# A change to a kernel

A Trainium2 kernel in raw Bass. Each change is traced through the code before it is run; then its result is given, and at the end why.

## The inputs

From the reference program:

~~~python
kernel_name = 'mk_gnn_preln_d2_gnn_r16_1deaf7'
~~~

The reference program's inputs, by name, type and shape:

~~~text
x: float32 [6250, 256]
src: int32 [100000]
dst: int32 [100000]
L0_gnn_Wp1: float32 [256, 256]
L0_gnn_bp1: float32 [256]
L0_gnn_Wm1: float32 [256, 512]
L0_gnn_bm1: float32 [256]
L0_gnn_Wm2: float32 [256, 512]
L0_gnn_bm2: float32 [256]
L0_gnn_Wm3: float32 [256, 512]
L0_gnn_bm3: float32 [256]
L0_gnn_ln2_g: float32 [256]
L0_gnn_ln2_b: float32 [256]
L0_gnn_ln3_g: float32 [256]
L0_gnn_ln3_b: float32 [256]
L1_gnn_Wq: float32 [256, 256]
L1_gnn_bq: float32 [256]
L1_gnn_Wk: float32 [256, 256]
L1_gnn_bk: float32 [256]
L1_gnn_Wv: float32 [256, 256]
L1_gnn_bv: float32 [256]
L1_gnn_Wo: float32 [256, 256]
L1_gnn_bo: float32 [256]
~~~

## The kernel

This version passes the check below. Parts that the changes do not touch are left out, as marked.

~~~python
from contextlib import ExitStack
import concourse.bass as bass
from concourse import mybir
F32, BF16, I32, I16 = mybir.dt.float32, mybir.dt.bfloat16, mybir.dt.int32, mybir.dt.int16
ALU, ACT, AX = mybir.AluOpType, mybir.ActivationFunctionType, mybir.AxisListType
P = 128
D = 256
KC = D // P
HEADS = 8
HD = D // HEADS
EPS = 1e-5
NEG = -1e30
FAR = 1_000_000.0
ACC = D + HEADS
KV = 2 * D
STATE = ACC + HEADS
SLOT = 4
R = 3
UN = 7
J = 9
UB = 3
W = 1024
COLS = W.bit_length() - 1
LEVELS = COLS + P.bit_length() - 1
NODES = 8192
class Count:
    def __init__(self, sem, start=0):
        self.sem, self.base = sem, start
    def of(self, i, u, per=UN):
        return self.base + (i * per + (u + 1))
    def close(self, n):
        self.base += n
class Chain:
    def __init__(self, eng, sem):
        self.eng, self.sem, self.base = eng, sem, 0
    def inc(self, ins):
        ins.then_inc(self.sem, 1)
        self.base += 1
        return self.base
    def link(self, ins):
        self.eng.wait_ge(self.sem, self.inc(ins))
def staged(eng, steps, un, stages):
    stages = [(delay, stage, rest[0] if rest else steps) for delay, stage, *rest in stages]
    turns = -(-max(delay + count for delay, _, count in stages) // un)
    def turn(i, active):
        for u in range(un):
            started = []
            for delay, stage, count in stages:
                d, uu = divmod(u - delay, un)
                if not active(delay, count, u):
                    continue
                parts = stage(i + d, uu)
                if parts is not None:
                    started.append(parts)
            while started:
                started = [parts for parts in started if next(parts, False) is not False]
    for t in range(turns):
        turn(t, lambda delay, count, u: 0 <= t * un + u - delay < count)
def gnn_kernel(nc, x, src, dst, wp1, bp1, wm1, bm1, wm2, bm2, wm3, bm3, g2, b2, g3, b3,
               wq, bq, wk, bk, wv, bv, wo, bo, out):
    N, E = x.shape[0], src.shape[0]
    NT = -(-N // P)
    NT = -(-NT // UN) * UN
    TAIL = N - (NT - 1) * P
    NB = -(-(-(-E // P)) // J)
    NB = -(-NB // UB) * UB
    CH = NB * J
    LASTE = E - (P - 1) * CH
    EMPTY = P * CH
    PAD = NT * P - 1
    RP = -(-(-(-(E + (SLOT - 1) * N) // SLOT)) // P)
    NBA = -(-(-(-RP // R)) // UB) * UB
    RP = NBA * R
    SL = RP * SLOT
    NOROW = P * RP
# ... lines 76 to 80 left out
    ahist = nc.dram_tensor("ahist", [NOROW + 1, STATE], F32, kind="Internal").ap()
# ... lines 82 to 90 left out
        return bass.AP(tensor=v.tensor, offset=v.offset, ap=[[0, n], [1, v.shape[0]]])
    with ExitStack() as top:
# ... lines 93 to 95 left out
        def sb(stack, name, shape, dt=F32):
            names[name] = names.get(name, 0) + 1
            return stack.enter_context(nc.sbuf_tensor(f"{name}_{names[name]}", shape, dt))
        def sem(name):
            return top.enter_context(nc.semaphore(name))
        X = sb(top, "X", [P, NT, D])
        src_ix = sb(top, "src_ix", [P, CH + 2 * J], I32)
        dst_ix = sb(top, "dst_ix", [P, max(CH + 2 * J, SL + UB * R * SLOT)], I32)
        reset = sb(top, "reset", [P, CH])
        row_reset = sb(top, "row_reset", [P, RP])
        row_node = sb(top, "row_node", [P, RP + UB * R], I32)
        ident = sb(top, "ident", [P, P])
# ... lines 108 to 116 stand in the diff
        stat = sb(top, "stat", [P, UN, 6])
        mv = sb(top, "mv", [P, UN, 2])
        sd = sb(top, "sd", [P, UN])
        rstd = sb(top, "rstd", [P, NT])
        nmr = sb(top, "nmr", [P, NT])
        rows_upto = sb(top, "rows_upto", [P, NT])
# ... lines 123 to 130 stand in the diff
        s_load = sem("s_load")
        s_misc = Count(sem("s_misc"))
        s_misc2 = Count(sem("s_misc2"))
        c_stat, c_sd, c_norm, c_h, c_T, c_hT, c_mm, c_y, c_z, c_out, c_ix = (
# ... lines 135 to 144 left out
        c_eix, c_batch, c_w, c_e = (Count(sem(n)) for n in ("c_eix", "c_batch", "c_w", "c_e"))
        s_held = {"vector": sem("s_held_v"), "pool": sem("s_held_p")}
        s_pe = Count(sem("s_pe"))
        s_dve = Count(sem("s_dve"))
        chain = Chain(nc.vector, sem("chain"))
        def block():
            return nc.Block()
        def ring(stack, name, width=D):
            return sb(stack, name, [P, UN, width])
# ... lines 154 to 166 left out
        ones = sb(top, "ones", [P, P])
        keys_of = {w: nc.dram_tensor(f"keys{w}", [P * w + 2], I32, kind="Internal").ap() for w in (CH, RP)}
        with scope() as st0:
            zrow = sb(st0, "zrow", [1, D + STATE])
            pad2 = sb(st0, "pad2", [1, 2], I32)
            with block() as blk:
# ... lines 173 to 188 left out
                def _(sp):
# ... lines 190 to 194 left out
                    for dest, v in ((src_ix, src), (dst_ix, dst)):
                        sp.dma_start(dest[0:P - 1, 0:CH], v[0:full].rearrange("(p j) -> p j", j=CH)).then_inc(s_load, 16)
                        sp.dma_start(dest[P - 1:P, 0:LASTE], v[full:E].rearrange("(p j) -> p j", p=1)).then_inc(s_load, 16)
                    sp.dma_start(X[0:TAIL, NT - 1, :], x[(NT - 1) * P:N, :]).then_inc(s_load, 16)
                    sp.dma_start(hist[EMPTY:EMPTY + 1, :], zrow[:, 0:D]).then_inc(s_load, 16)
                    sp.dma_start(ahist[NOROW:NOROW + 1, :], zrow[:, D:D + STATE]).then_inc(s_load, 16)
                    for w, keys in keys_of.items():
                        sp.dma_start(keys[0:1].rearrange("(a b) -> a b", a=1), pad2[:, 0:1]).then_inc(s_load, 16)
                        sp.dma_start(keys[P * w + 1:P * w + 2].rearrange("(a b) -> a b", a=1), pad2[:, 1:2]).then_inc(s_load, 16)
# ... lines 204 to 226 stand in the diff
                sp.dma_start(keys[1:P * CH + 1].rearrange("(p j) -> p j", j=CH), self.order[:, 0:CH]).then_inc(s_misc2.sem, 16)
                sp.wait_ge(s_misc2.sem, s_misc2.base + 16)
# ... lines 229 to 234 stand in the diff
                v.wait_ge(s_misc2.sem, s_misc2.base + 32)
                chain.link(v.tensor_copy(nearf[:, :], self.near[:, :]))
# ... lines 237 to 259 stand in the diff
                s_misc2.close(32)
        def norm_stages(v, a, of_y):
            def stats(i, u):
                at = chain.inc(v.bn_stats(stat[:, u, :], of_y(i, u)))
# ... lines 264 to 278 left out
        def project(weights, emit, stores, store_sp, per_out, now, later, begin=None, shuffle=None):
            loaded = s_misc2.base + 16 * len(now)
            with scope() as st, block() as blk:
                h, hT = ring(st, "h"), ring(st, "hT")
# ... lines 283 to 355 left out
        def max_pass(G, side, tiles, marks=None):
# ... lines 357 to 434 left out
            def __init__(self, st, w, bias, from_x, to_x=None):
                self.w, self.bias, self.from_x, self.to_x = w, bias, from_x, to_x
                self.h, self.hT = sb(st, "h", [P, UB, D]), sb(st, "hT", [P, D])
                self.turned, self.product = bank[7][:, 0:D], bank[7][:, D:2 * D]
# ... lines 439 to 475 left out
            def close(self):
                for c in (c_T, c_hT, c_mm, c_keep):
                    c.close(NT)
                if self.from_x:
                    c_h.close(NT)
                else:
                    for b in range(UB):
                        s_tile[b].close(len(range(b, NT, UB)) * 16)
        def is_first(i, b, k=0, first=1):
            return isinstance(i, int) and i * UB + b < first and k == 0
        def times(i, b, per, k=None):
            return i * (UB * per) + (b * per + (per if k is None else k))
# ... lines 488 to 490 left out
                self.half = [sb(st, "half", [P, W // 2]) for _ in range(2)]
                self.other = [wide[:, n * W // 2:(n + 1) * W // 2] for n in range(2)]
                self.swapped = trio[:, 0:W]
                self.perm = sb(st, "perm", [P, 2 * (LEVELS - COLS) - 1, P])
# ... lines 495 to 497 left out
                self.before = sb(st, "before", [NT, P])
# ... lines 499 to 636 left out
        class Degrees:
            KEEP_AT = 4
# ... lines 639 to 696 left out
            def close(self):
                pass
        class Sorting:
            KEEP_AT = 4
            def __init__(self, sort):
                self.sort = sort
# ... lines 703 to 716 left out
            def close(self):
                pass
        class Spread:
            KEEP_AT = 7
            LOOK, FIND, TAKE, BEGIN = 1, 4, 7, 14
            def __init__(self, st, sort):
                self.sort = sort
                self.window, self.ti = (sb(st, n, [P, SL], I32) for n in ("window", "ti"))
                self.a, self.b = (sb(st, n, [P, SL]) for n in ("a", "b"))
                self.c = sort.full[1][:, 0:SL]
                self.moved = sb(st, "moved", [P, W // 2 + SL])
                self.first = sb(st, "first", [P, 1])
                self.own_i, self.own, self.at = sb(st, "own_i", [P, 1], I32), sb(st, "own", [P, 1]), sb(st, "at", [P, 1], I32)
                self.value, self.iota = trio[:, 0:SL], wide[:, 0:SL]
                self.looked, self.found, self.stored, self.taken = (sem("spread_" + n) for n in ("looked", "found", "stored", "taken"))
                self.const0 = const_base[0]
                const_base[0] += 2
                self.need = 0
# ... lines 735 to 836 left out
            def close(self):
                pass
        def divide(v, a, by, quot, rest, ti, tf):
            chain.link(v.tensor_scalar(tf, a, 1.0 / by, None, ALU.mult))
            chain.link(v.tensor_copy(ti, tf))
            chain.link(v.tensor_copy(quot, ti))
            chain.link(v.scalar_tensor_tensor(out=rest, in0=quot, scalar=-float(by), in1=a, op0=ALU.mult, op1=ALU.add))
            for op, bound, step in ((ALU.is_lt, 0.0, -1.0), (ALU.is_ge, float(by), 1.0)):
                chain.link(v.tensor_scalar(tf, rest, bound, step, op, ALU.mult))
                chain.link(v.tensor_tensor(quot, quot, tf, ALU.add))
                chain.link(v.scalar_tensor_tensor(out=rest, in0=tf, scalar=-float(by), in1=rest, op0=ALU.mult, op1=ALU.add))
        class RowNodes:
            def __init__(self, space):
                parts, start = [], 0
                for size in (RP, RP, UN * P, UN * P, UN * RP, 2 * RP):
                    parts.append(space[:, start:start + size])
                    start += size
                self.iota, self.all1, eq, gt, ge, ti = parts
                self.eq, self.gt, self.ge = (x.rearrange("p (u e) -> p u e", u=UN) for x in (eq, gt, ge))
                self.ti = ti.bitcast(I32)
                self.made, self.mm = Count(sem("node_made"), 0), Count(sem("node_mm"), 0)
                self.total = bank[7][:, 0:RP]
                self.const0 = const_base[0]
                const_base[0] += 1
# ... lines 861 to 875 left out
            def tensor(self, pe):
                def count(i, u):
                    pe.wait_ge(self.made.sem, self.made.base + (i * (UN * 3) + (u + 1) * 3))
                    first = isinstance(i, int) and i * UN + u == 0
# ... lines 880 to 883 left out
            def finish(self, v):
                v.wait_ge(self.mm.sem, self.mm.base + NT)
                chain.link(v.tensor_scalar(row_node[:, 0:RP], self.total, float(PAD), None, ALU.min))
        def find_rows(degrees, sort):
# ... lines 888 to 898 stand in the diff
                def _(g):
                    g.affine_select(out=upto, in_=ones[:, :], compare_op=ALU.is_ge, fill=0.0, base=0,
                                    pattern=[[1, P]], channel_multiplier=-1).then_inc(s_const, 1)
                @blk.tensor
                def _(pe):
                    pe.wait_ge(sort.perms, sort.perms_all)
                    pe.wait_ge(s_dve.sem, s_dve.base + 1)
                    pe.matmul(bank[6][:, 0:2 * HIGH], sort.perm[:, LOW.bit_length() - 1, :], sums, start=True, stop=True).then_inc(s_pe.sem, 1)
                    pe.wait_ge(s_const, const0 + 1)
# ... lines 908 to 915 left out
                def _(v):
# ... lines 917 to 933 left out
                    for k, (own, none, dest) in enumerate(((by_dst, EMPTY, node_ix), (rows_own[:, :], NOROW, node_ix2), (by_src, 0, None))):
# ... lines 935 to 937 left out
                        chain.link(v.tensor_tensor(c, c, t, ALU.subtract))
                        chain.link(v.tensor_tensor(c, bank[2 * k][:, 0:NT], c, ALU.add))
                        if dest is None:
                            chain.link(v.tensor_tensor(c, c, by_src, ALU.subtract))
                            continue
# ... lines 943 to 949 stand in the diff
                    chain.link(v.tensor_tensor(has, rows_own[:, :], rows_upto[:, :], ALU.subtract))
                    chain.link(v.scalar_tensor_tensor(out=cum[2], in0=has, scalar=float(SLOT), in1=cum[2], op0=ALU.mult, op1=ALU.add))
                    v.sem_inc(s_dve.sem, 1)
                    divide(v, rows_upto[:, :], RP, end_row[:, :], end_col[:, :], ti, has)
                    v.wait_ge(s_pe.sem, s_pe.base + 3)
                    chain.link(v.tensor_copy(sort.before[:, :], bank[7][0:NT, 0:P]))
                    v.sem_inc(s_dve.sem, 1)
# ... lines 957 to 962 left out
        def carry_max(G):
            last = G[UB - 1][:, J - 1, :]
            with ExitStack() as st, block() as blk:
                scanned = sb(st, "scanned", [P, KC, P])
                found = sb(st, "found", [P, D])
                m0 = s_misc.base
# ... lines 969 to 992 left out
                def _(g):
                    g.wait_ge(s_dve.sem, s_dve.base + 1)
                    g.indirect_dma_start(found[:, :], None, hist, bass.IndirectOffsetOnAxis(fix_ix[:, 0:1], 0),
                                         bounds_check=EMPTY - 1, oob_is_err=False).then_inc(s_misc.sem, 16)
                    g.wait_ge(s_dve.sem, s_dve.base + 3)
                    g.indirect_dma_start(hist, bass.IndirectOffsetOnAxis(fix_ix[:, 0:1], 0), found[:, :], None,
                                         bounds_check=EMPTY - 1, oob_is_err=False).then_inc(s_misc.sem, 16)
# ... lines 1000 to 1003 left out
        def node_gathers(blk, pool, table, width, last, nodes=None):
            @blk.gpsimd
            def _(g):
                if nodes:
                    nodes.pool(g)
                def gather(i, u):
                    g.wait_ge(c_ix.sem, c_ix.of(i, u))
                    g.wait_ge(c_T.sem, c_T.of(i - 1, u))
                    g.indirect_dma_start(pool[:, u, 0:width], None, table, bass.IndirectOffsetOnAxis(nix[:, u:u + 1], 0)).then_inc(s_gat[u].sem, 16)
                staged(g, NT, UN, [(0, gather)])
        def place_ix(v, rows_of):
            def stage(i, u):
                v.wait_ge(s_gat[u].sem, s_gat[u].base + i * 16)
                v.tensor_copy(nix[:, u:u + 1], rows_of[:, bass.ds(i * UN + u, 1)]).then_inc(c_ix.sem, 1)
            return stage
# ... lines 1019 to 1025 stand in the diff
                node_gathers(blk, pool, hist, D, EMPTY, nodes)
                final = c_out if residual else c_z
                store_at = 11 if residual else 7
                def small(u):
                    return bank[2 + TURNED[u]][:, 0:D]
# ... lines 1031 to 1118 left out
                for c in (c_stat, c_sd, c_norm, c_out):
                    c.close(NT)
            for u in range(UN):
                s_gat[u].close(NT // UN * 16)
# ... lines 1123 to 1147 stand in the diff
                    def gather(i, b):
                        g.wait_ge(c_eix.sem, c_eix.base + times(i, b, 2))
                        for r in range(R):
                            g.indirect_dma_start(qs[b][:, r, :], None, qtab, bass.IndirectOffsetOnAxis(ix[:, b, R * SLOT + r:R * SLOT + r + 1], 0)).then_inc(s_query[b], 16)
                        for k in range(R * SLOT):
                            g.indirect_dma_start(kvs[b][:, k, :], None, kvtab, bass.IndirectOffsetOnAxis(ix[:, b, k:k + 1], 0)).then_inc(s_eg[b].sem, 16)
                    staged(g, NBA, UB, [(0, gather)])
# ... lines 1155 to 1163 stand in the diff
                        n = i * UB + b
                        kv, top_m = kvs[b], state[b][:, :, ACC:STATE]
# ... lines 1166 to 1223 stand in the diff
                    def store(i, b):
                        sp.wait_ge(c_batch.sem, c_batch.of(i, b, UB))
                        sp.dma_start(ahist_p[:, bass.ds((i * UB + b) * R, R), :], state[b][:, :, :]).then_inc(s_hs[b].sem, 16)
# ... lines 1227 to 1320 stand in the diff
                h, hT, o, pool = ring(st, "h"), ring(st, "hT"), ring(st, "o"), ring(st, "pool", STATE)
                node_gathers(blk, pool, ahist, STATE, NOROW)
                @blk.vector
                def _(v):
                    def divide(i, u):
                        v.wait_ge(s_gat[u].sem, s_gat[u].base + (i * 16 + 16))
                        at = chain.inc(v.reciprocal(rz[:, u, :], pool[:, u, D:ACC]))
                        yield
                        v.wait_ge(chain.sem, at)
                        v.tensor_tensor(h[:, u, :].rearrange("p (d h) -> p d h", h=HEADS),
                                        pool[:, u, 0:D].rearrange("p (d h) -> p d h", h=HEADS),
                                        rz[:, u, None, :].to_broadcast([P, HD, HEADS]), ALU.mult).then_inc(c_h.sem, 1)
# ... lines 1333 to 1380 left out
        with scope() as l0:
# ... lines 1382 to 1406 left out
            with scope() as g:
                G = [sb(g, f"G{b}", [P, J, D]) for b in range(UB)]
                end_row, end_col = sb(g, "end_row", [P, NT]), sb(g, "end_col", [P, NT])
                sort = Sort(g)
# ... lines 1411 to 1415 left out
                carry_max(G)
                combine(G, U, w_m1b, None, None, True, RowNodes(G[0][:, :, :].rearrange("p k f -> p (k f)").bitcast(BF16)))
                with scope() as c:
                    max_pass(G, Sorting(sort), LayerInput(c, w_m2a, v_m2, False))
                carry_max(G)
# ... lines 1421 to 1427 stand in the diff
        empty = sb(top, "empty", [P, SL])
        with scope() as l1:
            w_q, w_o = sb(l1, "w_q", [P, KC, D]), sb(l1, "w_o", [P, KC, D])
# ... lines 1431 to 1462 left out
            with scope() as a:
                state = [sb(a, f"state{b}", [P, R, STATE]) for b in range(UB)]
# ... lines 1465 to 1490 left out
~~~

## The check

Each version is built for the chip and then run in the instruction-level simulator with its race detector on. The run must end, and the outputs must be finite and agree with the reference within bounds. A version can fail by a data race, a semaphore race, a deadlock, NaN or inf, wrong values, a read of memory that it has not written, or a refusal by the build. The simulator fills memory that was never written with NaN and refuses most reads of bytes that still belong to an earlier tile.

## Change 1, to the kernel above

~~~diff
--- before.py
+++ after.py
@@ -108,9 +108,9 @@
         node_ix = sb(top, "node_ix", [P, NT], I32)
         node_ix2 = sb(top, "node_ix2", [P, NT], I32)
         fix_ix = sb(top, "fix_ix", [P, 1], I32)
-        row_fix_ix = sb(top, "row_fix_ix", [P, 1], I32)
+        row_fix_ix = sb(top, "row_fix_ix", [P, R], I32)
         Rrow = sb(top, "Rrow", [P, P])
-        row_Rrow = sb(top, "row_Rrow", [P, P])
+        row_Rrow = sb(top, "row_Rrow", [P, P * R])
         eps = sb(top, "eps", [P, 1])
         ix = sb(top, "ix", [P, UB, R * SLOT + R], I32)
         nix = sb(top, "nix", [P, UN], I32)
@@ -123,8 +123,8 @@
         rows_own = sb(top, "rows_own", [P, NT])
         trio = top.enter_context(nc.psum_tensor("trio", [P, 3 * 512], F32))
         wide = top.enter_context(nc.psum_tensor("wide", [P, 3 * 512], F32))
-        single = [top.enter_context(nc.psum_tensor(f"bank{n}", [P, 512], F32)) for n in (3, 7)]
-        bank = [t[:, n * 512:(n + 1) * 512] for t in (trio, wide) for n in range(3)] + [t[:, :] for t in single]
+        tail = top.enter_context(nc.psum_tensor("tail", [P, 2 * 512], F32))
+        bank = [t[:, n * 512:(n + 1) * 512] for t in (trio, wide) for n in range(3)] + [tail[:, n * 512:(n + 1) * 512] for n in range(2)]
         bank = bank[0:3] + [bank[6]] + bank[3:6] + [bank[7]]
         s_const = sem("s_const")
         const_base = [11]
@@ -204,23 +204,23 @@
                     sp.wait_ge(s_load, 16 * 12)
             loads = 12
         class Marks:
-            def __init__(self, st, order, CH, reset, fix, passing, space):
-                self.order, self.CH, self.reset, self.fix, self.passing = order, CH, reset, fix, passing
+            def __init__(self, st, order, CH, reset, fix, passing, space, chains=1):
+                self.order, self.CH, self.reset, self.fix, self.passing, self.chains = order, CH, reset, fix, passing, chains
                 parts, start = [], 0
-                for size in (CH + 2, CH + 2, CH + 1, CH, CH):
+                for size in (CH + 2, CH + 2, CH + 1, CH, CH, P * chains):
                     parts.append(space[:, start:start + size])
                     start += size
-                self.near, self.nearf, self.neq, self.jp, self.jpi = parts
+                self.near, self.nearf, self.neq, self.jp, self.jpi, self.flagw = parts
                 self.near, self.jpi = self.near.bitcast(I32), self.jpi.bitcast(I32)
                 self.first_i = sb(st, "first_i", [P, 1], I32)
                 self.firstf = sb(st, "firstf", [P, 1])
-                self.end = sb(st, "end", [P, 1])
-                self.flag = sb(st, "flag", [P, 1])
-                self.flagw = sb(st, "flagw", [P, P])
+                self.end = sb(st, "end", [P, chains])
+                self.flag = sb(st, "flag", [P, chains])
+                self.flagw = self.flagw.rearrange("p (n c) -> p n c", c=chains)
                 self.const0 = const_base[0]
                 const_base[0] += 2
             def pool(self, g):
-                g.iota(self.jpi[:, :], [[1, self.CH]], base=0, channel_multiplier=0).then_inc(s_const, 1)
+                g.iota(self.jpi[:, :], [[1, self.chains], [self.chains, self.CH // self.chains]], base=0, channel_multiplier=0).then_inc(s_const, 1)
                 g.iota(self.first_i[:, :], [[0, 1]], base=0, channel_multiplier=self.CH).then_inc(s_const, 1)
             def sync(self, sp):
                 CH, keys = self.CH, keys_of[self.CH]
@@ -229,6 +229,10 @@
                 sp.dma_start(self.near[:, :], bass.AP(tensor=keys.tensor, offset=keys.offset, ap=[[CH, P], [1, CH + 2]])).then_inc(s_misc2.sem, 16)
             def vector(self, v):
                 CH, jp, nearf, neq, end, flag = self.CH, self.jp, self.nearf, self.neq, self.end, self.flag
+                C = self.chains
+                def chained(ap):
+                    return ap.rearrange("p (c n) -> p c n", c=C)
+                own, fresh = chained(nearf[:, 1:CH + 1]), chained(neq[:, 0:CH])[:, :, 0]
                 v.wait_ge(s_const, self.const0 + 2)
                 chain.inc(v.tensor_copy(jp[:, :], self.jpi[:, :]))
                 chain.inc(v.tensor_copy(self.firstf[:, :], self.first_i[:, :]))
@@ -237,23 +241,25 @@
                 chain.link(v.tensor_tensor(neq[:, :], nearf[:, 0:CH + 1], nearf[:, 1:CH + 2], ALU.not_equal))
                 chain.inc(v.tensor_scalar(self.reset[:, :], neq[:, 0:CH], NEG, None, ALU.mult))
                 chain.link(v.tensor_scalar(jp[:, :], jp[:, :], FAR, None, ALU.add))
-                chain.inc(v.memset(self.reset[:, 0:1], NEG))
+                chain.inc(v.memset(chained(self.reset[:, 0:CH])[:, :, 0], NEG))
                 chain.link(v.scalar_tensor_tensor(out=jp[:, :], in0=neq[:, 1:CH + 1], scalar=-FAR, in1=jp[:, :],
                                                   op0=ALU.mult, op1=ALU.add))
-                chain.inc(v.tensor_tensor(flag[:, :], nearf[:, 1:2], nearf[:, CH:CH + 1], ALU.not_equal))
-                chain.link(v.tensor_reduce(end[:, :], jp[:, :], AX.X, ALU.min))
-                chain.inc(v.tensor_tensor(flag[:, :], flag[:, :], neq[:, 0:1], ALU.max))
-                chain.link(v.scalar_tensor_tensor(out=end[:, :], in0=neq[:, 0:1], scalar=FAR,
+                chain.inc(v.tensor_tensor(flag[:, :], own[:, :, 0], own[:, :, CH // C - 1], ALU.not_equal))
+                chain.link(v.tensor_reduce(end[:, :], chained(jp[:, :]), AX.X, ALU.min))
+                chain.inc(v.tensor_tensor(flag[:, :], flag[:, :], fresh, ALU.max))
+                chain.link(v.scalar_tensor_tensor(out=end[:, :], in0=fresh, scalar=FAR,
                                                   in1=end[:, :], op0=ALU.mult, op1=ALU.add))
-                chain.inc(v.tensor_scalar(self.flagw[:, :], ones[:, :], flag[:, 0:1], None, ALU.mult))
-                chain.link(v.tensor_tensor(end[:, :], end[:, :], self.firstf[:, :], ALU.add))
+                chain.inc(v.tensor_tensor(self.flagw[:, :, :], ident[:, :, None].to_broadcast([P, P, C]),
+                                          flag[:, None, :].to_broadcast([P, P, C]), ALU.mult))
+                chain.link(v.tensor_scalar(end[:, :], end[:, :], self.firstf[:, 0:1], None, ALU.add))
                 chain.link(v.tensor_copy(self.fix[:, :], end[:, :]))
                 v.sem_inc(s_dve.sem, 1)
                 v.wait_ge(s_pe.sem, s_pe.base + 1)
-                chain.link(v.tensor_scalar(self.passing[:, :], bank[3][:, 0:P], NEG, None, ALU.mult))
+                chain.link(v.tensor_scalar(self.passing[:, :], bank[3][:, 0:P * C], NEG, None, ALU.mult))
             def tensor(self, pe):
                 pe.wait_ge(s_dve.sem, s_dve.base + 1)
-                pe.matmul(bank[3][:, 0:P], self.flagw[:, :], ident[:, :], start=True, stop=True).then_inc(s_pe.sem, 1)
+                pe.matmul(bank[3][:, 0:P * self.chains], ones[:, :], self.flagw[:, :, :].rearrange("p n c -> p (n c)"),
+                          start=True, stop=True).then_inc(s_pe.sem, 1)
             def close(self):
                 s_dve.close(1)
                 s_pe.close(1)
@@ -888,11 +894,11 @@
             HIGH, LOW = degrees.HIGH, degrees.LOW
             with ExitStack() as st, block() as blk:
                 space, parts, start = degrees.hot[:, :].bitcast(F32), [], 0
-                for size in [P, 2 * HIGH] + 10 * [NT]:
+                for size in [P, 2 * HIGH] + 14 * [NT]:
                     parts.append(space[:, start:start + size])
                     start += size
                 upto, sums, by_dst, by_src, has, ti, *sets = parts
-                ti, tot, cum = ti.bitcast(I32), sets[0:3], sets[3:6]
+                ti, tot, cum, stepped = ti.bitcast(I32), sets[0:3], sets[3:6], sets[6:10]
                 const0 = const_base[0]
                 const_base[0] += 1
                 @blk.gpsimd
@@ -943,7 +949,14 @@
                         if k:
                             chain.inc(v.tensor_copy(rows_upto[:, :], c))
                         chain.link(v.tensor_scalar(has, own, 0.0, None, ALU.is_gt))
-                        chain.link(v.tensor_scalar(c, c, -1.0 - none, None, ALU.add))
+                        chain.link(v.tensor_scalar(c, c, -1.0, None, ALU.add))
+                        if k:
+                            quot, rest, sub, step = stepped
+                            divide(v, c, RP, quot, rest, ti, sub)
+                            divide(v, rest, NBA, quot, step, ti, sub)
+                            chain.link(v.scalar_tensor_tensor(out=c, in0=step, scalar=R - 1.0, in1=c, op0=ALU.mult, op1=ALU.add))
+                            chain.link(v.scalar_tensor_tensor(out=c, in0=quot, scalar=1.0 - NBA, in1=c, op0=ALU.mult, op1=ALU.add))
+                        chain.link(v.tensor_scalar(c, c, -float(none), None, ALU.add))
                         chain.link(v.tensor_tensor(c, c, has, ALU.mult))
                         chain.link(v.tensor_scalar(c, c, float(none), float(none), ALU.add, ALU.min))
                         chain.link(v.tensor_copy(dest[:, :], c))
@@ -1019,7 +1032,8 @@
         def combine(G, U, w, gain, bias, to_table, beside=None):
             residual = gain is not None
             with scope() as st, block() as blk:
-                hT, o, y, pool = (ring(st, n) for n in ("hT", "o", "y", "pool"))
+                hT, o, pool = (ring(st, n) for n in ("hT", "o", "pool"))
+                y = G[2][:, 0:UN, :]
                 if residual:
                     cur = G[1][:, 0:UN, :]
                 nodes = beside
@@ -1123,25 +1137,26 @@
                 s_cur[u].close(NT // UN * 16 * residual)
                 s_st[u].close(NT // UN * 16 * to_table)
         def attention_pass(st, state, empty):
-            kvs = [sb(st, f"kv{b}", [P, R * SLOT, KV]) for b in range(UB)]
+            kvs = [sb(st, f"kv{b}", [P, SLOT * R, KV]) for b in range(UB)]
             qs = [sb(st, f"q{b}", [P, R, D]) for b in range(UB)]
-            s = sb(st, "s", [P, R, SLOT, HEADS])
+            s = sb(st, "s", [P, SLOT + 1, R, HEADS])
             row_max = sb(st, "row_max", [P, R, HEADS])
-            w = sb(st, "w", [P, UB, R * SLOT + R, HEADS])
-            tmp = sb(st, "tmp", [P, ACC])
-            second = sb(st, "second", [P, R, D])
+            w = sb(st, "w", [P, UB, SLOT + 1, R, HEADS])
             z_row = sb(st, "z_row", [P, R, HEADS])
             c_query = sem("att_query")
             s_query = [sem(f"att_q{b}") for b in range(UB)]
             query = wide[:, 0:R * D].rearrange("p (r f) -> p r f", f=D)
-            wts = [bank[n][:, 0:(R * SLOT + R) * HEADS].rearrange("p (k h) -> p k h", h=HEADS) for n in (3, 6, 7)]
-            PAIRS = R * SLOT // 2
-            even = trio[:, 0:PAIRS * D].rearrange("p (m f) -> p m f", f=D)
-            by_row = even.rearrange("p (r a) f -> p a r f", a=2)
+            wts = [bank[6][:, b * 128:b * 128 + (SLOT + 1) * R * HEADS].rearrange("p (e r h) -> p e r h", r=R, h=HEADS) for b in range(UB)]
+            held = tail[:, 0:R * ACC].rearrange("p (r f) -> p r f", f=ACC)
+            HALF = SLOT * R // 2
+            first = trio[:, 0:HALF * D].rearrange("p (k f) -> p k f", f=D)
             GATHERS = R * SLOT
-            EXPS = R + 1
+            of_slot = dst_ix[:, 0:SL].rearrange("p (r n e) -> p r n e", r=R, e=SLOT)
+            empty_of = empty[:, 0:SL].rearrange("p (r n e) -> p r n e", r=R, e=SLOT)
+            of_row = row_node[:, 0:RP].rearrange("p (r n) -> p r n", r=R)
+            reset_of = row_reset[:, 0:RP].rearrange("p (r n) -> p r n", r=R)
             def heads(ap):
-                return ap.rearrange("p (d h) -> p d h", h=HEADS)
+                return ap.rearrange("p r (d h) -> p r d h", h=HEADS)
             with block() as blk:
                 @blk.gpsimd
                 def _(g):
@@ -1155,9 +1170,10 @@
                 @blk.vector
                 def _(v):
                     def place(b, n):
-                        v.tensor_copy(ix[:, b, 0:R * SLOT], dst_ix[:, bass.ds(n * (R * SLOT), R * SLOT)]).then_inc(c_eix.sem, 1)
-                        v.tensor_copy(ix[:, b, R * SLOT:R * SLOT + R], row_node[:, bass.ds(n * R, R)]).then_inc(c_eix.sem, 1)
-                    chain.link(v.memset(state[UB - 1][:, R - 1, :], 0.0))
+                        if n < NBA:
+                            v.tensor_copy(ix[:, b, 0:R * SLOT].rearrange("p (e r) -> p r e", r=R), of_slot[:, :, n, :]).then_inc(c_eix.sem, 1)
+                            v.tensor_copy(ix[:, b, R * SLOT:R * SLOT + R], of_row[:, :, n]).then_inc(c_eix.sem, 1)
+                    chain.link(v.memset(state[UB - 1][:, :, :], 0.0))
                     for m in range(UB):
                         place(m, m)
                     def score(i, b):
@@ -1166,58 +1182,49 @@
                         v.wait_ge(c_query, times(i, b, 1))
                         v.wait_ge(s_eg[b].sem, s_eg[b].base + (i * (16 * GATHERS) + 16 * GATHERS))
                         v.wait_ge(s_hs[b].sem, s_hs[b].base + i * 16)
-                        keys = kv[:, :, 0:D].rearrange("p (r e) f -> p r e f", e=SLOT)
-                        chain.link(v.tensor_tensor(keys, keys, query[:, :, None, :].to_broadcast([P, R, SLOT, D]), ALU.mult))
-                        chain.link(v.tensor_reduce(s[:, :, :, :].rearrange("p r e h -> p (r e) h"),
+                        keys = kv[:, :, 0:D].rearrange("p (e r) f -> p e r f", r=R)
+                        chain.link(v.tensor_tensor(keys, keys, query[:, None, :, :].to_broadcast([P, SLOT, R, D]), ALU.mult))
+                        scores = s[:, 0:SLOT, :, :]
+                        chain.link(v.tensor_reduce(scores.rearrange("p e r h -> p (e r) h"),
                                                    kv[:, :, 0:D].rearrange("p k (h d) -> p k h d", h=HEADS), AX.X, ALU.add))
-                        flat = s[:, :, :, :].rearrange("p r e h -> p (r e) h")
-                        chain.link(v.tensor_tensor(flat, flat, empty[:, bass.ds(n * (R * SLOT), R * SLOT)][:, :, None]
-                                                   .to_broadcast([P, R * SLOT, HEADS]), ALU.add))
-                        chain.link(v.tensor_reduce(row_max[:, :, :], s[:, :, :, :].rearrange("p r e h -> p r h e"), AX.X, ALU.max))
-                        def before(r):
-                            return top_m[:, r - 1, :] if r else state[(b - 1) % UB][:, R - 1, ACC:STATE]
-                        for r in range(R):
-                            chain.link(v.scalar_tensor_tensor(out=top_m[:, r, :], in0=before(r), scalar=row_reset[:, bass.ds(n * R + r, 1)],
-                                                              in1=row_max[:, r, :], op0=ALU.add, op1=ALU.max))
-                        for r in range(R):
-                            v.scalar_tensor_tensor(out=w[:, b, R * SLOT + r, :], in0=before(r), scalar=row_reset[:, bass.ds(n * R + r, 1)],
-                                                   in1=top_m[:, r, :], op0=ALU.add, op1=ALU.subtract).then_inc(c_w.sem, 1)
-                        v.tensor_tensor(w[:, b, 0:R * SLOT, :].rearrange("p (r e) h -> p r e h", e=SLOT), s[:, :, :, :],
-                                        top_m[:, :, None, :].to_broadcast([P, R, SLOT, HEADS]), ALU.subtract).then_inc(c_w.sem, 1)
-                    def carry_on(i, b):
-                        for r in range(R):
-                            before = state[b][:, r - 1, 0:ACC] if r else state[(b - 1) % UB][:, R - 1, 0:ACC]
-                            chain.link(v.tensor_tensor(heads(tmp[:, :]), heads(before),
-                                                       wts[b][:, R * SLOT + r, None, :].to_broadcast([P, ACC // HEADS, HEADS]), ALU.mult))
-                            chain.inc(v.tensor_tensor(state[b][:, r, 0:D], by_row[:, 0, r, :], tmp[:, 0:D], ALU.add))
-                            chain.link(v.tensor_tensor(state[b][:, r, D:ACC], z_row[:, r, :], tmp[:, D:ACC], ALU.add))
-                        v.sem_inc(c_batch.sem, 1)
+                        chain.inc(v.tensor_tensor(s[:, SLOT, :, :], state[(b - 1) % UB][:, :, ACC:STATE],
+                                                  reset_of[:, :, n:n + 1].to_broadcast([P, R, HEADS]), ALU.add))
+                        chain.link(v.tensor_tensor(scores, scores, empty_of[:, :, n, :].rearrange("p r e -> p e r")[:, :, :, None]
+                                                   .to_broadcast([P, SLOT, R, HEADS]), ALU.add))
+                        chain.link(v.tensor_reduce(row_max[:, :, :], scores.rearrange("p e r h -> p r h e"), AX.X, ALU.max))
+                        chain.link(v.tensor_tensor(top_m, row_max[:, :, :], s[:, SLOT, :, :], ALU.max))
+                        v.tensor_tensor(w[:, b, :, :, :], s[:, :, :, :], top_m[:, None, :, :].to_broadcast([P, SLOT + 1, R, HEADS]),
+                                        ALU.subtract).then_inc(c_w.sem, 1)
                     def weigh(i, b):
                         v.wait_ge(c_e.sem, c_e.of(i, b, UB))
-                        vals = kvs[b][:, :, D:KV].rearrange("p (m a) f -> p a m f", a=2)
-                        by_slot = wts[b][:, 0:R * SLOT, :]
-                        factor = by_slot.rearrange("p (m a) h -> p a m h", a=2)
-                        for a, to in enumerate((even, vals[:, 1, :, :])):
-                            chain.inc(v.tensor_tensor(to.rearrange("p m (d h) -> p m d h", h=HEADS),
-                                                      vals[:, a, :, :].rearrange("p m (d h) -> p m d h", h=HEADS),
-                                                      factor[:, a, :, None, :].to_broadcast([P, PAIRS, HD, HEADS]), ALU.mult))
-                        chain.link(v.tensor_reduce(z_row[:, :, :], by_slot.rearrange("p (r e) h -> p r h e", e=SLOT), AX.X, ALU.add))
-                        odd = vals[:, 1, :, :].rearrange("p (r a) f -> p a r f", a=2)
-                        chain.inc(v.tensor_tensor(by_row[:, 0, :, :], by_row[:, 0, :, :], odd[:, 0, :, :], ALU.add))
-                        chain.link(v.tensor_tensor(second[:, :, :], by_row[:, 1, :, :], odd[:, 1, :, :], ALU.add))
+                        vals, by_slot = kvs[b][:, :, D:KV], wts[b][:, 0:SLOT, :, :]
+                        for half, to in enumerate((first, vals[:, HALF:2 * HALF, :])):
+                            part = slice(half * HALF, (half + 1) * HALF)
+                            chain.inc(v.tensor_tensor(to.rearrange("p k (d h) -> p k d h", h=HEADS),
+                                                      vals[:, part, :].rearrange("p k (d h) -> p k d h", h=HEADS),
+                                                      by_slot.rearrange("p e r h -> p (e r) h")[:, part, None, :]
+                                                      .to_broadcast([P, HALF, HD, HEADS]), ALU.mult))
+                        chain.inc(v.tensor_reduce(z_row[:, :, :], by_slot.rearrange("p e r h -> p r h e"), AX.X, ALU.add))
+                        chain.link(v.tensor_tensor(heads(held), heads(state[(b - 1) % UB][:, :, 0:ACC]),
+                                                   wts[b][:, SLOT, :, None, :].to_broadcast([P, R, ACC // HEADS, HEADS]), ALU.mult))
+                        chain.inc(v.tensor_tensor(vals[:, HALF:2 * HALF, :], first, vals[:, HALF:2 * HALF, :], ALU.add))
+                        chain.link(v.tensor_tensor(state[b][:, :, D:ACC], held[:, :, D:ACC], z_row[:, :, :], ALU.add))
                         place(b, i * UB + b + UB)
-                        chain.link(v.tensor_tensor(by_row[:, 0, :, :], by_row[:, 0, :, :], second[:, :, :], ALU.add))
-                    staged(v, NBA, UB, [(0, score), (1, carry_on), (0, weigh)])
+                        chain.link(v.tensor_tensor(held[:, :, 0:D], held[:, :, 0:D], vals[:, HALF:HALF + R, :], ALU.add))
+                        v.tensor_tensor(state[b][:, :, 0:D], held[:, :, 0:D], vals[:, HALF + R:2 * HALF, :], ALU.add).then_inc(c_batch.sem, 1)
+                    def settled(i, b):
+                        v.wait_ge(c_batch.sem, c_batch.of(i, b, UB))
+                    staged(v, NBA, UB, [(0, score), (0, weigh), (1, settled)])
                 @blk.scalar
                 def _(a):
                     def bring(i, b):
                         a.wait_ge(s_query[b], i * (16 * R) + 16 * R)
                         if not is_first(i, b):
-                            a.wait_ge(c_w.sem, c_w.base + times(i, b - 1, EXPS))
+                            a.wait_ge(c_w.sem, c_w.base + times(i, b - 1, 1))
                         a.activation(query, qs[b][:, :, :], ACT.Copy).then_inc(c_query, 1)
                     def expo(i, b):
-                        a.wait_ge(c_w.sem, c_w.base + times(i, b, EXPS))
-                        a.activation(wts[b], w[:, b, :, :], ACT.Exp).then_inc(c_e.sem, 1)
+                        a.wait_ge(c_w.sem, c_w.base + times(i, b, 1))
+                        a.activation(wts[b], w[:, b, :, :, :], ACT.Exp).then_inc(c_e.sem, 1)
                     staged(a, NBA, UB, [(0, bring), (0, expo)])
                 @blk.sync
                 def _(sp):
@@ -1227,94 +1234,104 @@
                     staged(sp, NBA, UB, [(0, store)])
                     for b in range(UB):
                         sp.wait_ge(s_hs[b].sem, s_hs[b].base + (NBA // UB) * 16)
-            c_eix.close(2 * (NBA + UB))
+            c_eix.close(2 * NBA)
             c_batch.close(NBA)
-            c_w.close(NBA * EXPS)
+            c_w.close(NBA)
             c_e.close(NBA)
             for b in range(UB):
                 s_eg[b].close(NBA // UB * 16 * GATHERS)
                 s_hs[b].close(NBA // UB * 16)
         def carry_attention(state):
-            last = state[UB - 1][:, R - 1, :]
+            last = state[UB - 1]
             G8 = P // HEADS
+            ALL = P * R
             with ExitStack() as st, block() as blk:
-                spread = sb(st, "spread", [P, 2, G8, HEADS])
-                mc = sb(st, "mc", [P, P + 1])
-                ar = sb(st, "ar", [P, 2, P])
-                part = sb(st, "part", [P, 3, P])
-                sc = sb(st, "sc", [P, 3, P + 1])
-                found = sb(st, "found", [P, STATE])
-                top_m = sb(st, "top_m", [P, HEADS])
-                e2 = sb(st, "e2", [P, 2, HEADS])
-                add = sb(st, "add", [P, ACC])
+                wide_z = sb(st, "wide_z", [P, 2, R, G8, HEADS])
+                mc = sb(st, "mc", [P, ALL + 1])
+                ar = sb(st, "ar", [P, 2, ALL])
+                part = sb(st, "part", [P, 3, ALL])
+                sc = sb(st, "sc", [P, 3, ALL + 1])
+                found = sb(st, "found", [P, R, STATE])
+                top_m = sb(st, "top_m", [P, R, HEADS])
+                e2 = sb(st, "e2", [P, 2, R, HEADS])
+                add = sb(st, "add", [P, R, ACC])
+                turned = [bank[k][:, 0:ALL] for k in range(4)]
+                carried = wide.rearrange("p (r x) -> p r x", r=R)
                 m0 = s_misc.base
+                def chains_of(ap):
+                    return ap.rearrange("p (n r) -> p r n", r=R)
                 @blk.tensor
                 def _(pe):
                     pe.wait_ge(s_dve.sem, s_dve.base + 1)
-                    ins = (last[:, 0:P], last[:, P:2 * P], spread[:, 0, :, :].rearrange("p a b -> p (a b)"),
-                           spread[:, 1, :, :].rearrange("p a b -> p (a b)"))
-                    for k, a in enumerate(ins):
-                        t = pe.transpose(bank[0][:, k * P:(k + 1) * P], a, ident[:, :])
+                    for r in range(R):
+                        ins = (last[:, r, 0:P], last[:, r, P:2 * P], wide_z[:, 0, r, :, :].rearrange("p a b -> p (a b)"),
+                               wide_z[:, 1, r, :, :].rearrange("p a b -> p (a b)"))
+                        for k, a in enumerate(ins):
+                            t = pe.transpose(chains_of(turned[k])[:, r, :], a, ident[:, :])
                     t.then_inc(s_pe.sem, 1)
                     pe.wait_ge(s_dve.sem, s_dve.base + 3)
-                    for k, a in enumerate((sc[:, 0, 0:P], sc[:, 1, 0:P], sc[:, 2, 0:P], mc[:, 0:P])):
-                        t = pe.transpose(bank[1][:, k * P:(k + 1) * P], a, ident[:, :])
+                    for r in range(R):
+                        for k, a in enumerate((sc[:, 0, 0:ALL], sc[:, 1, 0:ALL], sc[:, 2, 0:ALL], mc[:, 0:ALL])):
+                            t = pe.transpose(carried[:, r, k * P:(k + 1) * P], chains_of(a)[:, r, :], ident[:, :])
                     t.then_inc(s_pe.sem, 1)
                 @blk.scalar
                 def _(a):
                     a.wait_ge(s_dve.sem, s_dve.base + 2)
                     a.activation(ar[:, :, :], ar[:, :, :], ACT.Exp).then_inc(c_e.sem, 1)
                     a.wait_ge(s_dve.sem, s_dve.base + 4)
-                    a.activation(e2[:, :, :], e2[:, :, :], ACT.Exp).then_inc(c_e.sem, 1)
+                    a.activation(e2[:, :, :, :], e2[:, :, :, :], ACT.Exp).then_inc(c_e.sem, 1)
                 @blk.vector
                 def _(v):
-                    chain.inc(v.memset(found[:, :], 0.0))
+                    chain.inc(v.memset(found[:, :, :], 0.0))
                     for k in range(2):
-                        chain.link(v.tensor_copy(spread[:, k, :, :], last[:, None, D + k * HEADS:ACC + k * HEADS]
-                                                 .to_broadcast([P, G8, HEADS])))
+                        chain.link(v.tensor_copy(wide_z[:, k, :, :, :], last[:, :, None, D + k * HEADS:ACC + k * HEADS]
+                                                 .to_broadcast([P, R, G8, HEADS])))
                     v.sem_inc(s_dve.sem, 1)
                     chain.inc(v.memset(mc[:, 0:1], NEG))
                     chain.link(v.memset(sc[:, :, 0:1], 0.0))
                     v.wait_ge(s_pe.sem, s_pe.base + 1)
-                    chain.link(v.tensor_tensor_scan(mc[:, 1:P + 1], row_Rrow[:, :], bank[0][:, 3 * P:4 * P], NEG, ALU.add, ALU.max))
-                    chain.inc(v.tensor_tensor(ar[:, 0, :], bank[0][:, 3 * P:4 * P], mc[:, 1:P + 1], ALU.subtract))
-                    chain.link(v.tensor_tensor(ar[:, 1, :], mc[:, 0:P], row_Rrow[:, :], ALU.add))
-                    chain.link(v.tensor_tensor(ar[:, 1, :], ar[:, 1, :], mc[:, 1:P + 1], ALU.subtract))
+                    chain.link(v.tensor_tensor_scan(mc[:, 1:ALL + 1], row_Rrow[:, :], turned[3], NEG, ALU.add, ALU.max))
+                    chain.inc(v.tensor_tensor(ar[:, 0, :], turned[3], mc[:, 1:ALL + 1], ALU.subtract))
+                    chain.link(v.tensor_tensor(ar[:, 1, :], mc[:, 0:ALL], row_Rrow[:, :], ALU.add))
+                    chain.link(v.tensor_tensor(ar[:, 1, :], ar[:, 1, :], mc[:, 1:ALL + 1], ALU.subtract))
                     v.sem_inc(s_dve.sem, 1)
                     v.wait_ge(c_e.sem, c_e.base + 1)
                     for k in range(3):
-                        chain.link(v.tensor_tensor(part[:, k, :], bank[0][:, k * P:(k + 1) * P], ar[:, 0, :], ALU.mult))
+                        chain.link(v.tensor_tensor(part[:, k, :], turned[k], ar[:, 0, :], ALU.mult))
                     for k in range(3):
-                        chain.link(v.tensor_tensor_scan(sc[:, k, 1:P + 1], ar[:, 1, :], part[:, k, :], 0.0, ALU.mult, ALU.add))
+                        chain.link(v.tensor_tensor_scan(sc[:, k, 1:ALL + 1], ar[:, 1, :], part[:, k, :], 0.0, ALU.mult, ALU.add))
                     v.sem_inc(s_dve.sem, 1)
                     v.wait_ge(s_pe.sem, s_pe.base + 2)
-                    v.wait_ge(s_misc.sem, m0 + 16)
-                    chain.link(v.tensor_tensor(top_m[:, :], bank[1][:, 3 * P:3 * P + HEADS], found[:, ACC:STATE], ALU.max))
-                    chain.inc(v.tensor_tensor(e2[:, 0, :], found[:, ACC:STATE], top_m[:, :], ALU.subtract))
-                    chain.link(v.tensor_tensor(e2[:, 1, :], bank[1][:, 3 * P:3 * P + HEADS], top_m[:, :], ALU.subtract))
+                    v.wait_ge(s_misc.sem, m0 + 16 * R)
+                    over = carried[:, :, 3 * P:3 * P + HEADS]
+                    chain.link(v.tensor_tensor(top_m[:, :, :], over, found[:, :, ACC:STATE], ALU.max))
+                    chain.inc(v.tensor_tensor(e2[:, 0, :, :], found[:, :, ACC:STATE], top_m[:, :, :], ALU.subtract))
+                    chain.link(v.tensor_tensor(e2[:, 1, :, :], over, top_m[:, :, :], ALU.subtract))
                     v.sem_inc(s_dve.sem, 1)
                     v.wait_ge(c_e.sem, c_e.base + 2)
                     def by_head(ap):
-                        return ap.rearrange("p (d h) -> p d h", h=HEADS)
+                        return ap.rearrange("p r (d h) -> p r d h", h=HEADS)
                     def factor(k):
-                        return e2[:, k, None, :].to_broadcast([P, ACC // HEADS, HEADS])
-                    chain.inc(v.tensor_tensor(by_head(found[:, 0:ACC]), by_head(found[:, 0:ACC]), factor(0), ALU.mult))
-                    chain.link(v.tensor_tensor(by_head(add[:, :]), by_head(bank[1][:, 0:ACC]), factor(1), ALU.mult))
-                    chain.link(v.tensor_tensor(found[:, 0:ACC], found[:, 0:ACC], add[:, :], ALU.add))
+                        return e2[:, k, :, None, :].to_broadcast([P, R, ACC // HEADS, HEADS])
+                    chain.inc(v.tensor_tensor(by_head(found[:, :, 0:ACC]), by_head(found[:, :, 0:ACC]), factor(0), ALU.mult))
+                    chain.link(v.tensor_tensor(by_head(add[:, :, :]), by_head(carried[:, :, 0:ACC]), factor(1), ALU.mult))
+                    chain.link(v.tensor_tensor(found[:, :, 0:ACC], found[:, :, 0:ACC], add[:, :, :], ALU.add))
                     v.sem_inc(s_dve.sem, 1)
                 @blk.gpsimd
                 def _(g):
                     g.wait_ge(s_dve.sem, s_dve.base + 1)
-                    g.indirect_dma_start(found[:, :], None, ahist, bass.IndirectOffsetOnAxis(row_fix_ix[:, 0:1], 0),
-                                         bounds_check=NOROW - 1, oob_is_err=False).then_inc(s_misc.sem, 16)
+                    for r in range(R):
+                        g.indirect_dma_start(found[:, r, :], None, ahist, bass.IndirectOffsetOnAxis(row_fix_ix[:, r:r + 1], 0),
+                                             bounds_check=NOROW - 1, oob_is_err=False).then_inc(s_misc.sem, 16)
                     g.wait_ge(s_dve.sem, s_dve.base + 5)
-                    g.indirect_dma_start(ahist, bass.IndirectOffsetOnAxis(row_fix_ix[:, 0:1], 0), found[:, :], None,
-                                         bounds_check=NOROW - 1, oob_is_err=False).then_inc(s_misc.sem, 16)
-                    g.wait_ge(s_misc.sem, m0 + 32)
+                    for r in range(R):
+                        g.indirect_dma_start(ahist, bass.IndirectOffsetOnAxis(row_fix_ix[:, r:r + 1], 0), found[:, r, :], None,
+                                             bounds_check=NOROW - 1, oob_is_err=False).then_inc(s_misc.sem, 16)
+                    g.wait_ge(s_misc.sem, m0 + 32 * R)
             s_pe.close(2)
             s_dve.close(5)
             c_e.close(2)
-            s_misc.close(32)
+            s_misc.close(32 * R)
         def finish(w, bias):
             with ExitStack() as st, block() as blk:
                 rz = sb(st, "rz", [P, UN, HEADS])
@@ -1421,7 +1438,7 @@
                 combine(G, U, w_m2b, v_g2, v_b2, True)
                 with scope() as c:
                     spread = Spread(c, sort)
-                    row_marks = Marks(c, row_node, RP, row_reset, row_fix_ix, row_Rrow, sort.perm[:, :, :].rearrange("p m f -> p (m f)"))
+                    row_marks = Marks(c, row_node, RP, row_reset, row_fix_ix, row_Rrow, sort.perm[:, :, :].rearrange("p m f -> p (m f)"), R)
                     max_pass(G, spread, LayerInput(c, w_m3a, v_m3, False, v_b3), row_marks)
                 carry_max(G)
                 combine(G, U, w_m3b, v_g3, None, False)
~~~

### Trace

1. The hunks, in order.
   - `row_fix_ix` becomes [P, R] and `row_Rrow` becomes [P, P*R]. The singles become `tail`, a two-bank PSUM tensor.
   - `Marks` gains `chains`. `flagw` moves into `space`, the `jpi` iota becomes two-level, and the matmul becomes ones against a masked identity, P*R = 384 columns in `bank[3]`.
   - `find_rows` adds four [P, NT] scratch pieces and a row permutation for k = 1.
   - `combine` puts `y` on `G[2]`.
   - `attention_pass`: the kv layout becomes slot-major, the exponents are packed in `bank[6]`, `held` sits in `tail`, and `tmp`, `second` and `carry_on` go. Stages become score, weigh, settled, and the `c_w` and `c_eix` totals change.
   - `carry_attention` works on R chains, with larger SBUF tiles, PSUM in `bank[0..3]` and `wide`, and `s_misc` closing at 32*R.
   - `row_marks` passes R.

2. Bank map. The list before reordering is trio 0-2, wide 0-2, tail 0-1. The line `bank[0:3] + [bank[6]] + bank[3:6] + [bank[7]]` makes `bank[3]` and `bank[7]` the tail halves and `bank[4..6]` the wide ones. Names match the earlier layout, and eight banks in all fit PSUM.

3. Does the `Marks` matmul stay inside one bank? 384 fp32 is 1536 bytes of 2048. Output column (n, c) sums over partitions k of `ident[k, n] * flag[k, c]`, which is flag[n, c], in every output row. With C = 1 that reproduces the old broadcast. `ones` and `ident` are full [P, P] tiles, and `flagw` is written before `s_dve` rises. The legal operands are SBUF in, PSUM out.

4. Row permutation. `quot` is the partition from dividing by RP, `rest` the row in it; dividing by NBA gives chain `quot` and place `step`. The goal is p*RP + step*R + chain. Starting from p*RP + chain*NBA + step, adding step*(R-1) and chain*(1-NBA) gives exactly that. `divide` uses `quot` as output only after the first `quot` is finished with, and every operation in it is linked. Sound.

5. `combine`: `y` takes 7 of the 9 slots of `G[2]`; `cur` uses `G[1]` and `RowNodes` uses `G[0]`. The three do not overlap. The remaining users are left out.

6. PSUM in the attention pass. `query` is 768 columns (bank 4 and half of bank 5). `wts[b]` starts at b*128 and takes 120 columns of bank 6. `held` is 3*264 = 792 of tail's 1024, and `first` is 6*256 = 1536, all of trio. Could ScalarE write bank 6 while VectorE reads another `wts`? `expo` of n+1 waits for `c_w` from `score(n+1)`, whose issue follows the link after the `held` multiply of `weigh(n)`. That link waits for the total chain count, so all bank 6 reads of `weigh(n)` are finished. `bring` of n+1 waits for `c_w` of n, after the linked read of `query`. Both are ordered.

7. Counts. `times(i, b, 1)` is 3i+b+1, and `c_w` and `c_query` rise once per n, so 1, 2, 3 for the first trips. `c_eix` gets 6 from the initial places, then 2 per `weigh` while n+3 < NBA, so 2*NBA in all, matching `close(2 * NBA)`. The gather for n waits for 2(n+1); the last trip is met by the place of trip NBA-4. No deadlock appears here.

8. Buffer reuse of `kvs[b]`. The gather of trip n+3 waits on one line, `g.wait_ge(c_eix.sem, c_eix.base + times(i, b, 2))`, before writing `kvs[b][:, k, :]` for all 12 k. Which instruction supplies that count? With n = 0, trip 3 (i = 1, b = 0) waits for 8: 6 initial plus the two copies of `place(0, 3)` in `weigh(0)`. So the place is also the release of `kvs[0]`. Is VectorE done with `kvs[0]` by then?

9. After `place(b, i * UB + b + UB)` the new code still issues two reads of `vals`, which is `kvs[b][:, :, D:KV]`:
   `held[:, :, 0:D] ... vals[:, HALF:HALF + R, :]` (slots 6-8), then `state[b][:, :, 0:D] ... vals[:, HALF + R:2 * HALF, :]` (slots 9-11). The partial sums live there because the preceding add wrote `vals[:, HALF:2 * HALF, :]` in SBUF. Before the change, the one operation after `place` read `by_row` in PSUM and `second`, neither touched by a gather; the last `vals` reads were linked earlier.

10. Can another wait hold the gather? The printed gather has none: the `qs` gathers come first on the same queue but wait for nothing either, and the Trainium skill's DMA page says that ordering comes only from completion semaphores the issuer waits on. `c_batch` is waited on by the store and by `settled`, not by GpSimd. The place's copies complete and raise `c_eix` to 8 while the two later reads have not run. The DMA writes of slots 6-11, columns 256-511, are therefore unordered against those reads. The same holds for trip 1 against trip 4, a middle n against n+3, and up to n = NBA-4. The last three trips have no successor.

11. `settled`. Its order is score(n), weigh(n), settled(n-1). The final `state[b][:, :, 0:D]` write increments only `c_batch`, and `weigh(n)` reads `state[(b-1) % UB][:, :, 0:ACC]` before `settled(n-1)` waits. The chain links do not count that write. Later VectorE completions are awaited in between (`c_e` follows `c_w`), and the VectorE queue is strict FIFO by the skill, so whether this is flagged depends on the detector; it is weaker than step 9.

12. `carry_attention`: four turned groups of 384 columns fit `bank[0..3]`; `carried` has 512 columns per r. Every `tensor_tensor` has at most one PSUM input. `s_misc` reaches 16*3 after the reads and 32*3 at the end, in agreement with the waits. Space totals cannot be formed from the printed lines.

13. Weighing: no build fault or earlier deadlock was found. Step 9 is an unordered SBUF write against read, present on every schedule as a missing order from trip 0 onward. Wrong values could follow, but a race detector would report the access first. The forecast is a data race on `kvs[b]` between the gather of trip n+3 and the last two adds of `weigh(n)`; step 11 points the same way.

Verdict before the run: it fails with a data race (chance of passing: 6 in 100).

### Result

The version failed with a data race.

~~~text
RaceCondition: Single-core race (core 0)
WRITE(kv0_1) without proper synchronization with prior op READ(kv0_1) which is DVE instruction #5440, but this WRITE is only synchronized with DVE instructions through #5439. The current op is SDMA packets on SWDGE queue 0 (qPoolDynamic) engines 0,1,2,3,4,5,6,7,8,9,10,11,12,13,14,15 (#2558 on engine 0).
Prior Instruction I-31524 : DVE TensorTensor out=[dt.float32@tail_set:[[1024, 128], [264, 3], [1, 256]]] in=[dt.float32@tail_set:[[1024, 128], [264, 3], [1, 256]], dt.float32@kv0_1_set+3328:[[6144, 128], [512, 3], [1, 256]]] op=AluOpType.add  update:S[chain]++1
Current Instruction I-28068 :  PL DMACopy out=[dt.float32@kv0_1_set+3072:[[6144, 128], [1, 512]]] in=[dt.float32@kvtab_set:[[512, 6272], [1, 512]], dt.int32@ix_1_set+6:[[45, 128], [1, 1]], R[Pool_last_index_28066]] queue=qPoolDynamic mode=Copy oob_is_err=True cce_op=AluOpType.bypass single_packet=False ant_dge_precooked=False  update:S[s_eg0]+=16
~~~

## Trying a fix

Step 9 found this: the unsynchronised prior read, DVE #5440, is the chain-linked add on `held` over `kv0_1`, just past the #5439 that the gather knows through `c_eix`. The place must follow both final reads; `settled` already waits for `c_batch`, raised by the last one.

~~~diff
--- before.py
+++ after.py
@@ -1210,9 +1210,9 @@
                         chain.inc(v.tensor_tensor(vals[:, HALF:2 * HALF, :], first, vals[:, HALF:2 * HALF, :], ALU.add))
                         chain.link(v.tensor_tensor(state[b][:, :, D:ACC], held[:, :, D:ACC], z_row[:, :, :], ALU.add))
-                        place(b, i * UB + b + UB)
                         chain.link(v.tensor_tensor(held[:, :, 0:D], held[:, :, 0:D], vals[:, HALF:HALF + R, :], ALU.add))
                         v.tensor_tensor(state[b][:, :, 0:D], held[:, :, 0:D], vals[:, HALF + R:2 * HALF, :], ALU.add).then_inc(c_batch.sem, 1)
                     def settled(i, b):
                         v.wait_ge(c_batch.sem, c_batch.of(i, b, UB))
+                        place(b, i * UB + b + UB)
                     staged(v, NBA, UB, [(0, score), (0, weigh), (1, settled)])
                 @blk.scalar
~~~

Each release of `kvs[b]` now follows a wait for the last add that reads it. `settled(n)` runs after `weigh(n+1)` and before `score(n+2)`, so trip n+3 is placed before VectorE waits for it; `c_eix` still totals 2*NBA. The next link in `score` covers step 11 if completion on VectorE counts in order. The remaining risk is a second fault in `carry_attention`, which the first race may have hidden. Chance of passing: 85 in 100.

The patched version passed the check.

The patch cures the fault under the check; the patched version was not run on a chip. The try's "The place must follow both final reads" is too strict: even with the sums in `kvs[b]`, the place could stay where it was if the gather of trip n+3 itself waited for the `c_batch` count of trip n. With the patch, the place for trip n+3 comes after `weigh(n+1)`. A `c_batch` wait and the place at the end of `weigh` would be enough. The pass does not prove each hunk alone.

## Why change 1 failed

The message shows the deciding point: the gather's wait on `c_eix` orders it only after VectorE instructions through #5439, and the read of `kv0_1`, #5440, comes behind them. Before the change, the last `vals` reads were linked ahead of `place`. By the skill's page Trainium Architecture — The Big Picture, engines synchronize only through semaphores. Whether a chip's gather would overtake the reads is unclear: three query and six kv gathers precede slot 6.

The trace in hindsight. Steps 8 to 10 decided it, on the count of step 7; the counts hold: 2(n+1), hence 8 for trip 3, and 12 kv gathers.

Step 11's doubt concerns `state`, different bytes from the message. Step 13's "step 11 points the same way" is false under the check: `score(n)` issues linked instructions after that write, their completions are awaited before `weigh(n)` reads it, and the message counts VectorE instructions in order, "through #5439". The write and the read stay in the patched version unreported. Steps 5 and 12 left uses of `G[2]` and the space total to unprinted lines; the later pass, which keeps those hunks, shows no fault there under the check.

To carry over. When an increment lets a later transfer refill a buffer, list every use of that buffer and check that each is finished before the increment, or that another wait ahead of the transfer covers it, even if the increment is nominally for an index copy.
